# A change to a kernel

A Trainium2 kernel in Tile for eight cores. Each change is traced through the code before it is run; then its result is given, and at the end why.

## The inputs

From the reference program:

~~~python
kernel_name = 'mk_sandwich_d2_jaxref_r8_517e64'
~~~

The reference program's inputs, by name, type and shape, before any split over the cores:

~~~text
L0_attn_x: bfloat16 [4, 1024, 128]
L0_attn_Wq: bfloat16 [128, 128]
L0_attn_bq: bfloat16 [128]
L0_attn_Wk: bfloat16 [128, 128]
L0_attn_bk: bfloat16 [128]
L0_attn_Wv: bfloat16 [128, 128]
L0_attn_bv: bfloat16 [128]
L0_attn_Wo: bfloat16 [128, 128]
L0_attn_bo: bfloat16 [128]
L0_ffn_Wg: bfloat16 [16, 128]
L0_ffn_W1: bfloat16 [16, 128, 128]
L0_ffn_W2: bfloat16 [16, 64, 128]
L0_ffn_Ws1: bfloat16 [128, 256]
L0_ffn_Ws2: bfloat16 [128, 128]
L1_attn_norm_w: bfloat16 [128]
L1_attn_skip_w: bfloat16 [256, 128]
L1_attn_in_w: bfloat16 [256, 128]
L1_attn_conv_w: bfloat16 [256, 1, 4]
L1_attn_conv_b: bfloat16 [256]
L1_attn_Wd1: bfloat16 [64, 256]
L1_attn_Wd2_w: bfloat16 [256, 64]
L1_attn_Wd2_b: bfloat16 [256]
L1_attn_WB: bfloat16 [16, 256]
L1_attn_WC: bfloat16 [16, 256]
L1_attn_A_log: bfloat16 [256, 16]
L1_attn_W_D: bfloat16 [256]
L1_attn_out_w: bfloat16 [128, 256]
L1_ffn_gate_w: bfloat16 [8, 128]
L1_ffn_w1: bfloat16 [8, 341, 128]
L1_ffn_w2: bfloat16 [8, 341, 128]
L1_ffn_w3: bfloat16 [8, 128, 341]
~~~

## The kernel

This version passes the check below. Parts that the changes do not touch are left out, as marked.

~~~python
import numpy as np
from concourse import mybir
import concourse.bass as bass
from concourse.libnrt import PhysicalAddress, get_dma_mask_from_physical, logical_to_physical_core_id
dt = mybir.dt
AF = mybir.ActivationFunctionType
OP = mybir.AluOpType
F32, F16, BF, I32 = dt.float32, dt.float16, dt.bfloat16, dt.int32
EPS = 1e-5
HID = 341
HT = (114, 114, 113)
WOWN = 2 * 342 + 384
def input_shard_spec():
    chip = ("core_a", "core_b", "hbm")
    return {
        "L0_attn_x": (("core_a", "core_b"), "hbm", None),
        "L1_attn_skip_w": ("hbm", None),
        "L1_attn_Wd2_w": ("hbm", None),
        "L1_attn_Wd2_b": ("hbm",),
        "L1_attn_A_log": ("hbm", None),
        "L1_attn_W_D": ("hbm",),
        "L1_attn_out_w": (None, "hbm"),
# ... lines 23 to 43 left out
def _phys(arm, r):
    return logical_to_physical_core_id(arm.logical - arm.logical % 8 + r, arm.node_id_4, trn_type="TRN2")
def _engines(mask):
    return [e for e in range(16) if mask >> e & 1]
def _bits(es):
    return sum(1 << e for e in es)
def kernel(tc, ins, outs):
    nc = tc.nc
    V, S, G, T, SY = nc.vector, nc.scalar, nc.gpsimd, nc.tensor, nc.sync
    POOL = mybir.EngineType.Pool
# ... lines 54 to 62 left out
    def bc(ap, shape):
        return ap.to_broadcast(shape)
    import contextlib
    with contextlib.ExitStack() as es:
        ET = mybir.EngineType
        es.enter_context(tc.manual_schedule(engines={ET.PE, ET.Activation, ET.DVE, ET.Pool}))
        W = es.enter_context(tc.sbuf_pool(name="w", bufs=1))
        st = es.enter_context(tc.sbuf_pool(name="st", bufs=2))
        def wt(shape, d, name):
            return W.tile(shape, d, name=name)
        EXPLN = "natural_log_exp_and_others"
# ... lines 74 to 81 left out
        x0 = wt([128, 4, 128], BF, "x0")
        tv = lambda ap: ap.rearrange("p (q t) -> p t q", t=4)
# ... lines 84 to 87 left out
        S.dma_start(out=ke[:], in_=early_d[:, :])
# ... lines 89 to 123 left out
        sel16, sel8 = kl[:, 2296:3320], kl[:, 3320:4344]
# ... lines 125 to 140 left out
        wcol = wt([128, 3], BF, "wcol")
# ... lines 142 to 156 left out
        fin = wt([128, 4, 128], BF, "fin")
        gath = wt([128, 2, 8, 256], BF, "gath")
# ... lines 159 to 161 left out
        ident32 = wt([128, 128], F32, "ident32")
        bqkf = wt([128, 2], F32, "bqkf")
        cT16 = wt([128, 512], F16, "cT16")
# ... lines 165 to 168 left out
        cc = es.enter_context(tc.collective(
            replica_groups=[list(range(8))],
            shared_outs=[wall[:], s_peer[:], xfull[:], ysum[:], gath[:]],
            sems=6))
# ... lines 173 to 192 left out
        def aggr(b6, name="mv"):
            mv = st.tile([128, 4, 2], F32, name=name)
            for t in range(4):
                V.bn_aggr(mv[:, t, :], b6[:, t, :])
            return mv
        def stats(src):
            b6 = st.tile([128, 4, 6], F32, name="b6")
            for t in range(4):
                V.bn_stats(b6[:, t, :], src(t))
            return aggr(b6)
        def rstd(mv, scale=1.0, col=0):
            lv = st.tile([128, 4], F32, name="lv")
            rr = st.tile([128, 4], F32, name="rr%d" % col)
            S.activation(lv[:], mv[:, :, 1], AF.Ln, bias=epsc[:, col : col + 1], scale=scale)
            S.activation(rr[:], lv[:], AF.Exp, scale=-0.5)
            return rr
        def neg_mr(e, mv, r, name):
            o = st.tile([128, 4], F32, name=name)
            if e is V:
                V.scalar_tensor_tensor(o[:], mv[:, :, 0], -1.0, r, OP.mult, OP.mult)
            else:
                G.tensor_tensor(o[:], mv[:, :, 0], r, OP.mult)
                G.tensor_scalar(o[:], o[:], -1.0, None, OP.mult)
            return o
        shift = wt([128, 4], F32, "shift")
        def post(o_ps, x_prev, name, acc, eps_col=0):
            mv = stats(lambda t: o_ps[:, t, :])
            r = rstd(mv, col=eps_col)
            xn = W.tile([128, 4, 128], F32, name=name)
            b6 = st.tile([128, 4, 6], F32, name="b6")
            for t in range(5):
                if t < 4:
                    V.scalar_tensor_tensor(xn[:, t, :], o_ps[:, t, :], r[:, t : t + 1], x_prev[:, t, :], OP.mult, OP.add)
                if t:
                    V.bn_stats(b6[:, t - 1, :], xn[:, t - 1, :])
            mv2 = aggr(b6, "mv2")
            nm = neg_mr(G, mv, r[:], "nmacc")
            if acc == 0:
                G.tensor_copy(shift[:], nm[:])
            else:
                G.tensor_tensor(shift[:], shift[:], nm[:], OP.add)
            return xn, mv2
        TORD = (0, 1, 2, 3)
        def normed(x, nm, r, out_, plan=((0, V), (2, S), (3, G), (1, V))):
            for t, e in plan:
                if e is S:
                    S.activation(out_[:, t, :], x[:, t, :], AF.Identity, bias=nm[:, t : t + 1], scale=r[:, t : t + 1])
                else:
                    e.tensor_scalar(out_[:, t, :], x[:, t, :], r[:, t : t + 1], nm[:, t : t + 1], OP.mult, OP.add)
        with tc.psum_pool(name="p1", bufs=1) as P1, tc.sbuf_pool(name="wk1", bufs=2) as wk:
            def trp(d=F16):
                return P1.tile([128, 1024] if d != F32 else [128, 512], d, name="tr", tag="tr", bufs=2)
            def mmp(shape):
                return P1.tile(shape, F32, name="mm", tag="mm", bufs=6)
            def warm(n):
                z = mmp([128, 512])
                for _ in range(n):
                    T.matmul(z[:], lhsT=zero[:, 0:128], rhs=zero[:, 128:640], start=True, stop=True)
            warm(8)
            mv = stats(lambda t: x0[:, t, :])
# ... lines 253 to 255 left out
            r = rstd(mv)
            nm = neg_mr(V, mv, r[:], "nm")
            xh = wk.tile([128, 4, 128], F16, name="xh")
            normed(x0, nm, r, xh, ((0, V), (1, S), (2, V), (3, V)))
# ... lines 260 to 268 left out
            for t in TORD:
                T.transpose(p[:, t * 128 : (t + 1) * 128], xh[:, t, :], ident)
            xT = wk.tile([128, 512], F16, name="xT")
# ... lines 272 to 279 left out
            def feat(i, z):
                ee = wk.tile([128, 512], F32, name="fe")
                rr = wk.tile([128, 512], F32, name="fr")
                S.activation(ee[:], z[:], AF.Exp, bias=bqk[:, i : i + 1])
                V.tensor_scalar(rr[:], z[:], bqkf[:, i : i + 1], 0.0, OP.add, OP.max)
                o = wk.tile([128, 512], F16, name="qk%d" % i)
                V.scalar_tensor_tensor(o[:], ee[:], 1.0, rr[:], OP.min, OP.add)
                return o
# ... lines 288 to 293 left out
            vt = wk.tile([128, 4, 128], F16, name="vt")
            S.activation(vt[:], zv[:], AF.Copy, scale=1.0 / 16)
            S.activation(wT[:, 3, :], pw[:, 384:512], AF.Copy, scale=16.0)
            qx = wk.tile([128, 4, 512], F16, name="qx")
# ... lines 298 to 302 left out
            kt = wk.tile([128, 4, 128], F16, name="kt")
# ... lines 304 to 307 left out
            ssb = wk.tile([128, 3, 128], F16, name="ssb")
            oT = mmp([128, 512])
            cm4 = bc(cmask.unsqueeze(1), [128, 4, 128])
            KIND = "DAPDADPDAPDADADD"
            def scores(n):
                c, g = divmod(n, 4)
                sc = mmp([128, 4, 128])
                T.matmul(sc[:], lhsT=kT[32 * g : 32 * g + 32, c * 128 : (c + 1) * 128],
                         rhs=qx[32 * g : 32 * g + 32, :, c * 128 : (c + 1) * 128], start=True, stop=True)
                sm = wk.tile([128, 4, 128], F16, name="sm", bufs=8)
                if KIND[n] == "D":
                    V.tensor_tensor(sm[:], sc[:], cm4, OP.mult)
                else:
                    sf = wk.tile([128, 4, 128], F16, name="sf", bufs=6)
                    S.activation(sf[:], sc[:], AF.Copy)
                    (G if KIND[n] == "P" else V).tensor_tensor(sm[:], sf[:], cm4, OP.mult)
                return sm
            def values(n, sm):
                c, g = divmod(n, 4)
                for hh in range(4):
                    T.matmul(oT[32 * g : 32 * g + 32, c * 128 : (c + 1) * 128], lhsT=vexp[:, c, g, hh, :],
                             rhs=sm[:, hh, :], start=(c == 0 and hh == 0), stop=False, skip_group_check=True)
# ... lines 330 to 336 left out
            for n in range(4, 20, 2):
# ... lines 338 to 340 left out
                values(n - 4, sms[n - 4])
# ... lines 342 to 348 left out
            spre = wk.tile([128, 128], F16, name="spre")
            V.tensor_scalar(spre[:], s_peer[:], flag[:, 0:1], None, OP.mult)
            for c in range(1, 4):
                T.matmul(oT[:, c * 128 : (c + 1) * 128], lhsT=ssb[:, c - 1, :], rhs=qT[:, c * 128 : (c + 1) * 128],
                         start=False, stop=False, skip_group_check=True)
            T.matmul(oT[:], lhsT=spre[:], rhs=qT[:], start=False, stop=True, skip_group_check=True)
            oTs = wk.tile([128, 512], F16, name="oTs")
# ... lines 356 to 365 left out
            wgT = wt([128, 24], F32, "wgT")
# ... lines 367 to 369 left out
            for k in range(2):
                p = P1.tile([128, 1024], BF, name="mm", tag="mm", bufs=6)
# ... lines 372 to 374 left out
            p3 = trp(BF)
# ... lines 376 to 379 left out
            x1, mv = post(ao, x0, "x1", 0)
            S.activation(wown[:, 342 : 342 + HID], wp[1][:, 0:HID], AF.Copy)
            S.activation(wown[0:114, 684:940], p3[0:114, 0:256], AF.Copy)
            r = rstd(mv)
            nm = neg_mr(V, mv, r[:], "nm")
            xh = wk.tile([128, 4, 128], F32, name="xh32")
            normed(x1, nm, r, xh)
            S.activation(wown[0:113, 940:1068], p3[0:113, 256:384], AF.Copy)
            pp = [trp(F32), trp(F32)]
            for t in TORD:
                T.transpose(pp[t // 2][:, t % 2 * 128 : t % 2 * 128 + 128], xh[:, t, :], ident32[:])
            xT = wk.tile([128, 512], F16, name="xT")
            xT32 = wt([128, 512], F32, "xT32")
            V.tensor_copy(tv(xT32[:])[:, 0:2, :], pp[0][:, 0:256].rearrange("p (t q) -> p t q", t=2))
            S.activation(tv(xT32[:])[:, 2:4, :], pp[1][:, 0:256].rearrange("p (t q) -> p t q", t=2), AF.Copy)
            S.activation(tv(xT[:])[:, 0:2, :], pp[0][:, 0:256].rearrange("p (t q) -> p t q", t=2), AF.Copy)
            V.tensor_copy(tv(xT[:])[:, 2:4, :], pp[1][:, 0:256].rearrange("p (t q) -> p t q", t=2))
# ... lines 397 to 405 left out
            def router(lg, E, full):
                m8 = st.tile([128, 4, 8], F32, name="m8")
                for t in range(4):
                    V.max(m8[:, t, :], lg[:, t, :])
                d = st.tile([128, 4, E], F32, name="rd")
                e_ = st.tile([128, 4, E], F32, name="re")
                k_ = st.tile([128, 4, E], F32, name="rk")
                V.tensor_tensor(d[:], lg[:], bc(m8[:, :, 0:1], [128, 4, E]), OP.subtract)
                S.activation(e_[:], d[:], AF.Exp)
                S.preload_act_table_set("silu_and_others")
                V.tensor_tensor(k_[:], lg[:], bc(m8[:, :, 1:2], [128, 4, E]), OP.is_ge)
                em = st.tile([128, 4, E], F32, name="rem")
                V.tensor_tensor(em[:], e_[:], k_[:], OP.mult)
                den = st.tile([128, 4], F32, name="rden")
                V.reduce_sum(den[:], (e_ if full else em)[:], axis=mybir.AxisListType.X)
                V.reciprocal(den[:], den[:])
                cwt = st.tile([128, 4, E], F16, name="rcw")
                V.tensor_tensor(cwt[:], em[:], bc(den[:].unsqueeze(2), [128, 4, E]), OP.mult)
                return cwt
            lg = mmp([128, 4, 16])
            for t in range(4):
                T.matmul(lg[:, t, :], lhsT=tv(xT32[:])[:, t, :], rhs=wgT[:, 0:16], start=t == 0, stop=t == 3, skip_group_check=True)
            mo = mmp([128, 4, 128])
            def updown(j):
                gp, up = mmp([128, 512]), mmp([128, 512])
                if j == 8:
                    lhs = (ws1[:, 128:256], ws1[:, 0:128])
                else:
                    lhs = [w1[:, u, 2 * j : 2 * j + 2, :].rearrange("p a b -> p (a b)") for u in (1, 0)]
                T.matmul(gp[:], lhsT=lhs[0], rhs=xT[:], start=True, stop=True)
                T.matmul(up[:], lhsT=lhs[1], rhs=xT[:], start=True, stop=True)
                return gp, up
            def act(j, gp, up):
                sg = wk.tile([128, 512], F16, name="sg", bufs=4)
                S.activation(sg[:], gp[:], AF.Silu)
                if j < 8:
                    cb_ = mmp([128, 512])
                    T.matmul(cb_[:], lhsT=sel16[:, j * 128 : (j + 1) * 128], rhs=cT16[:], start=True, stop=True)
                    sg2 = wk.tile([128, 512], F16, name="sg2", bufs=4)
                    if j in (1, 3, 5):
                        cs = wk.tile([128, 512], F16, name="cs", bufs=4)
                        S.activation(cs[:], cb_[:], AF.Copy)
                        G.tensor_tensor(sg2[:], sg[:], cs[:], OP.mult)
                    else:
                        V.tensor_tensor(sg2[:], cb_[:], sg[:], OP.mult)
                    sg = sg2
                hT = wk.tile([128, 512], F16, name="hT", bufs=4)
                return sg, hT
            def down(j, hT):
                rw = ws2[:] if j == 8 else w2[:, j, :]
                for t in range(4):
                    T.matmul(mo[:, t, :], lhsT=tv(hT[:])[:, t, :], rhs=rw, start=(j == 8 and t == 0),
                             stop=(j == 7 and t == 3), skip_group_check=True)
            gu = {8: updown(8), 0: updown(0)}
            cwt = router(lg, 16, True)
# ... lines 461 to 463 left out
            V.tensor_copy(seq_(cT16[0:16, :]), tmaj(p[0:16, 0:512]))
            seq = (8, 0, 1, 2, 3, 4, 5, 6, 7)
            hts = {}
            def finish_h(n):
                up, sg, hT = hts[n]
                V.tensor_tensor(hT[:], up[:], sg[:], OP.mult)
            for n in range(11):
                if n < 9:
                    j = seq[n]
                    gp, up = gu.pop(j)
                    sg, hT = act(j, gp, up)
                    hts[n] = (up, sg, hT)
                if 1 <= n <= 9:
                    finish_h(n - 1)
                if n >= 1 and n + 1 < 9:
                    gu[seq[n + 1]] = updown(seq[n + 1])
                if n >= 2:
                    down(seq[n - 2], hts[n - 2][2])
# ... lines 482 to 491 left out
            x2, mv = post(mo, x1, "x2", 1)
            S.activation(inT[:, 1].rearrange("p a b -> p (a b)"), pin[1][:, 0:512], AF.Copy)
            p = P1.tile([128, 1024], BF, name="mm", tag="mm", bufs=6)
# ... lines 495 to 503 left out
            r = rstd(mv, scale=1.0 + EPS, col=1)
            nm = neg_mr(V, mv, r[:], "nm")
            xh = wk.tile([128, 4, 128], F16, name="xh")
            normed(x2, nm, r, xh)
            p = trp()
            for t in TORD:
# ... lines 510 to 526 left out
            r3 = rstd(mv)
# ... lines 528 to 535 left out
            nm3 = neg_mr(G, mv, r3[:], "nm3")
            xh3 = wt([128, 4, 128], F32, "xh3")
            for t in range(4):
                G.tensor_scalar(xh3[:, t, :], x2[:, t, :], r3[:, t : t + 1], nm3[:, t : t + 1], OP.mult, OP.add)
            cc.wait_inc(sem_w, inc, acquire=[wall[:]])
        with tc.psum_pool(name="p2", bufs=1, reuse_waits="tile") as P2, tc.sbuf_pool(name="wk2", bufs=2, reuse_waits="tile") as wk:
            def db():
                return P2.tile([128, 1024], F32, name="db", tag="db", bufs=2)
            def xb_():
                return P2.tile([128, 1024], F32, name="xb", tag="xb", bufs=1)
            def mm2(o, lhs, src, first=True, last=True):
                for h in range(2):
                    T.matmul(o[:, h * 512 : (h + 1) * 512], lhsT=lhs, rhs=src(h), start=first, stop=last, skip_group_check=True)
            def warm(n):
                z = db()
                for _ in range(n):
                    T.matmul(z[:, 0:512], lhsT=zero[:, 0:128], rhs=zero[:, 128:640], start=True, stop=True)
# ... lines 553 to 571 left out
            for b in range(2):
                q = P2.tile([128, 1024], F32, name="yps", tag="yps", bufs=1) if b else db()
# ... lines 574 to 584 left out
            def dpsum(j):
                dps[j] = db()
                if j < 4:
                    for _ in range(2):
                        T.matmul(dps[j][:, 0:512], lhsT=zero[:, 0:128], rhs=zero[:, 128:640], start=True, stop=True, skip_group_check=True)
                mm2(dps[j], sel_all[:, j * 128 : (j + 1) * 128], lambda h: delta[:, hs(h)])
            def decay(j):
                ab[j] = wk.tile([128, 1024], F32, name="ab", bufs=5)
                S.activation(ab[j][:], dps[j][:], AF.Exp, scale=aneg[:, j : j + 1])
            def xpsum(j, o):
                mm2(o, sel_all[:, j * 128 : (j + 1) * 128], lambda h: dx[:, hs(h)])
            def xcopy(j):
                o = xb_()
                xpsum(j, o)
                xb[j] = wk.tile([128, 1024], F16, name="xbs", bufs=4)
                S.activation(xb[j][:], o[:], AF.Copy)
            def inject(e, j):
                bb[j] = wk.tile([128, 1024], F16, name="bb", bufs=5)
                e.tensor_tensor(bb[j][:], xb[j][:], rep[0][:], OP.mult)
            def project(e, j):
                pr[j] = wk.tile([128, 1024], F16, name="pr", bufs=4)
                e.tensor_tensor(pr[j][:], hh[j][:], rep[1][:], OP.mult)
            def reduce(j):
                mm2(yps, rbig[:, 120 - 8 * j : 248 - 8 * j], lambda h: pr[j][:, hs(h)], j == 0, j == 15)
            POOL_BB = {2, 3, 5, 7, 9, 11, 13, 15}
            POOL_PR = {0, 1, 2, 4, 5, 6, 8, 9, 10, 12, 13, 14}
            o, q = db(), xb_()
            ab[0] = wk.tile([128, 1024], F32, name="ab", bufs=5)
            bb[0] = wk.tile([128, 1024], F16, name="bb", bufs=5)
            hh[0] = wk.tile([128, 1024], F16, name="hh", bufs=4)
# ... lines 615 to 626 left out
            bb[1] = wk.tile([128, 1024], F16, name="bb", bufs=5)
            V.tensor_tensor(bb[1][:], q[:], rep[0][:], OP.mult)
            dpsum(3)
            xcopy(2)
            decay(3)
            S.activation(rep[1][:], ro[1][:], AF.Copy, scale=1.0 / 64)
            yps = P2.tile([128, 1024], F32, name="yps", tag="yps", bufs=1)
            xcopy(3)
            inject(G, 2)
            inject(G, 3)
            for j in range(16):
# ... lines 638 to 641 left out
                if j:
                    hh[j] = wk.tile([128, 1024], F16, name="hh", bufs=4)
                if j and j + 3 in POOL_BB:
                    inject(G, j + 3)
                if j == 0:
# ... lines 647 to 652 left out
                if 2 <= j < 14 and j + 2 not in POOL_BB:
# ... lines 654 to 671 left out
            wdf = wt([128, 1], F32, "wdf")
            G.tensor_scalar(wdf[:], wcol[:, 1:2], 1.0 / 4096, None, OP.mult)
            pr15 = wk.tile([128, 1024], F16, name="pr", bufs=4)
            yg = wk.tile([128, 1024], F16, name="yg")
            yg2 = wk.tile([128, 1024], F16, name="yg2")
# ... lines 677 to 679 left out
            for h in range(2):
                V.scalar_tensor_tensor(yg[:, hs(h)], xs[:, 0, hs(h)], wdf[:, 0:1], yps[:, hs(h)], OP.mult, OP.add)
                V.tensor_tensor(yg2[:, hs(h)], yg[:, hs(h)], gate[:, hs(h)], OP.mult)
                o = P2.tile([128, 4, 128], F32, name="db", tag="db", bufs=2)
# ... lines 684 to 689 left out
        with tc.psum_pool(name="p3", bufs=1, reuse_waits="tile") as P3, tc.sbuf_pool(name="wk3", bufs=2, reuse_waits="tile") as wk:
            def mm3(shape, d=F32):
                return P3.tile(shape, d, name="m3", tag="m3", bufs=7)
            def warm(n):
                z = mm3([128, 512])
                for _ in range(n):
                    T.matmul(z[:], lhsT=zero[:, 0:128], rhs=zero[:, 128:640], start=True, stop=True)
            warm(32)
            zz = wt([128, 4, 128], F32, "zz")
            zq_ = wk.tile([128, 4, 128], F32, name="zq")
# ... lines 700 to 708 left out
            x3, mv = post(zz, x2, "x3", 2, 2)
            r = rstd(mv)
            S.preload_act_table_set("silu_and_others")
            nm = neg_mr(V, mv, r[:], "nm")
            x4 = wt([128, 4, 128], F32, "x4")
            normed(x3, nm, r, x4)
            pp = [mm3([128, 512]), mm3([128, 512])]
            for t in TORD:
                T.transpose(pp[t // 2][:, t % 2 * 128 : t % 2 * 128 + 128], x4[:, t, :], ident32[:])
            xT = wk.tile([128, 512], F16, name="xT")
            V.tensor_copy(tv(xT32[:])[:, 0:2, :], pp[0][:, 0:256].rearrange("p (t q) -> p t q", t=2))
            S.activation(tv(xT32[:])[:, 2:4, :], pp[1][:, 0:256].rearrange("p (t q) -> p t q", t=2), AF.Copy)
            S.activation(tv(xT[:])[:, 0:2, :], pp[0][:, 0:256].rearrange("p (t q) -> p t q", t=2), AF.Copy)
            V.tensor_copy(tv(xT[:])[:, 2:4, :], pp[1][:, 0:256].rearrange("p (t q) -> p t q", t=2))
            lg = mm3([128, 4, 8])
            for t in range(4):
                T.matmul(lg[:, t, :], lhsT=tv(xT32[:])[:, t, :], rhs=gwT, start=t == 0, stop=t == 3, skip_group_check=True)
            fo = P3.tile([128, 4, 128], F32, name="fo", tag="fo", bufs=1)
            def gatep(n):
                e, i = divmod(n, 3)
                h1 = mm3([128, 512])
                T.matmul(h1[0 : HT[i], :], lhsT=wall[:, e, i * 114 : i * 114 + HT[i]], rhs=xT[:], start=True, stop=True)
                return h1
            xrs = {}
            rsb = wt([128, 6, 512], F16, "rsb")
            def route(e):
                if e >= 2:
                    xr = wk.tile([128, 512], F16, name="xr", bufs=3)
# ... lines 737 to 741 left out
                xr = wk.tile([128, 512], F16, name="xr", bufs=3)
# ... lines 743 to 747 left out
            def upp(n):
                e, i = divmod(n, 3)
                h2 = mm3([128, 512])
                T.matmul(h2[0 : HT[i], :], lhsT=wall[:, e, 342 + i * 114 : 342 + i * 114 + HT[i]], rhs=(xrs[e] if e else xT)[:], start=True, stop=True)
                return h2
            def fdown(n, ac):
                e, i = divmod(n, 3)
                m = HT[i]
                for t in range(4):
                    T.matmul(fo[:, t, :], lhsT=tv(ac[0:m, :])[:, t, :], rhs=wall[0:m, e, 684 + i * 128 : 684 + (i + 1) * 128],
                             start=(n == 0 and t == 0), stop=(n == 23 and t == 3), skip_group_check=True)
# ... lines 759 to 761 left out
            m8 = st.tile([128, 4, 8], F32, name="m8")
            for t in range(4):
                V.max(m8[:, t, :], lg[:, t, :])
            d_ = st.tile([128, 4], F32, name="d_")
            th = st.tile([128, 4], F32, name="th")
            w2_ = st.tile([128, 4], F32, name="w2_")
            k1_ = st.tile([128, 4, 8], F32, name="k1_")
            k2_ = st.tile([128, 4, 8], F32, name="k2_")
            cwt = st.tile([128, 4, 8], F16, name="rcw8")
# ... lines 771 to 783 left out
            LAG = 4
            acs = {}
            for n in range(24 + LAG):
                if n < 24:
                    e, i = divmod(n, 3)
                    m = HT[i]
                    sg = wk.tile([128, 512], F16, name="sg", bufs=4)
                    S.activation(sg[0:m, :], h1s.pop(n)[0:m, :], AF.Silu)
                    h2 = h2s.pop(n) if n in h2s else upp(n)
                    ac = wk.tile([128, 512], F16, name="hT", bufs=LAG + 2)
# ... lines 794 to 799 left out
                    if e == 0:
                        a2 = wk.tile([128, 512], F16, name="hT2", bufs=3)
# ... lines 802 to 811 left out
            mv = stats(lambda t: fo[:, t, :])
            r = rstd(mv)
            nm = neg_mr(V, mv, r[:], "nm")
            V.tensor_tensor(nm[:], nm[:], shift[:], OP.add)
            yv = wt([128, 4, 128], F32, "yv")
            incs = []
            for t in range(4):
                V.scalar_tensor_tensor(yv[:, t, :], fo[:, t, :], r[:, t : t + 1], x3[:, t, :], OP.mult, OP.add)
                if t % 2:
                    S.activation(fin[:, t, :], yv[:, t, :], AF.Identity, bias=nm[:, t : t + 1])
                    incs.append(cc.remote_dma_broadcast_einops(
                        gath[:, t // 2], fin[:, t - 1 : t + 1, :].rearrange("p a b -> p (a b)"), remote_sem=sem_g[t // 2], repeat="R p f -> S p R f"))
                else:
                    V.tensor_scalar(fin[:, t, :], yv[:, t, :], nm[:, t : t + 1], None, OP.add)
# ... lines 826 to 831 left out
~~~

## The check

Each version is built for the chip and then run in the instruction-level simulator with its race detector on. The run must end, and the outputs must be finite and agree with the reference within bounds. A version can fail by a data race, a semaphore race, a deadlock, NaN or inf, wrong values, a read of memory that it has not written, or a refusal by the build. The simulator fills memory that was never written with NaN and refuses most reads of bytes that still belong to an earlier tile. Tile gives a tile its slot at its first write; tiles of one tag take their slots in the order in which the code first writes them, while other ready work may be reordered; a deadlock over slots is found when the kernel is built.

## Change 1, to the kernel above

~~~diff
--- before.py
+++ after.py
@@ -190,55 +190,59 @@
                         dsts=[bass.Dst(d, rid=pa.rid, pnc=pa.pnc, write_sem=sem.sem)],
                         alu_op=bass.HOSTGEN_ALU_COPY))
                 cc.remote_dma_fused(tr)
-        def aggr(b6, name="mv"):
-            mv = st.tile([128, 4, 2], F32, name=name)
-            for t in range(4):
-                V.bn_aggr(mv[:, t, :], b6[:, t, :])
+        GRP = ((0, 1), (2, 3))
+        shift = wt([128, 4], F32, "shift")
+        def stats(src, ts):
+            b6 = st.tile([128, 2, 6], F32, name="b6", bufs=4)
+            mv = st.tile([128, 2, 2], F32, name="mv", bufs=6)
+            for k, t in enumerate(ts):
+                V.bn_stats(b6[:, k, :], src(t))
+            for k in range(2):
+                V.bn_aggr(mv[:, k, :], b6[:, k, :])
             return mv
-        def stats(src):
-            b6 = st.tile([128, 4, 6], F32, name="b6")
-            for t in range(4):
-                V.bn_stats(b6[:, t, :], src(t))
-            return aggr(b6)
         def rstd(mv, scale=1.0, col=0):
-            lv = st.tile([128, 4], F32, name="lv")
-            rr = st.tile([128, 4], F32, name="rr%d" % col)
+            lv = st.tile([128, 2], F32, name="lv", bufs=4)
+            rr = st.tile([128, 2], F32, name="rr", bufs=8)
             S.activation(lv[:], mv[:, :, 1], AF.Ln, bias=epsc[:, col : col + 1], scale=scale)
             S.activation(rr[:], lv[:], AF.Exp, scale=-0.5)
             return rr
-        def neg_mr(e, mv, r, name):
-            o = st.tile([128, 4], F32, name=name)
+        def neg_mr(e, mv, r):
+            o = st.tile([128, 2], F32, name="nm", bufs=8)
             if e is V:
-                V.scalar_tensor_tensor(o[:], mv[:, :, 0], -1.0, r, OP.mult, OP.mult)
+                V.scalar_tensor_tensor(o[:], mv[:, :, 0], -1.0, r[:], OP.mult, OP.mult)
             else:
-                G.tensor_tensor(o[:], mv[:, :, 0], r, OP.mult)
+                G.tensor_tensor(o[:], mv[:, :, 0], r[:], OP.mult)
                 G.tensor_scalar(o[:], o[:], -1.0, None, OP.mult)
             return o
-        shift = wt([128, 4], F32, "shift")
-        def post(o_ps, x_prev, name, acc, eps_col=0):
-            mv = stats(lambda t: o_ps[:, t, :])
-            r = rstd(mv, col=eps_col)
+        def post(src, x_prev, name, acc, eps_col=0, **kw):
+            first = []
+            for ts in GRP:
+                mv = stats(src, ts)
+                first.append((mv, rstd(mv, col=eps_col)))
             xn = W.tile([128, 4, 128], F32, name=name)
-            b6 = st.tile([128, 4, 6], F32, name="b6")
-            for t in range(5):
-                if t < 4:
-                    V.scalar_tensor_tensor(xn[:, t, :], o_ps[:, t, :], r[:, t : t + 1], x_prev[:, t, :], OP.mult, OP.add)
-                if t:
-                    V.bn_stats(b6[:, t - 1, :], xn[:, t - 1, :])
-            mv2 = aggr(b6, "mv2")
-            nm = neg_mr(G, mv, r[:], "nmacc")
-            if acc == 0:
-                G.tensor_copy(shift[:], nm[:])
-            else:
-                G.tensor_tensor(shift[:], shift[:], nm[:], OP.add)
-            return xn, mv2
-        TORD = (0, 1, 2, 3)
-        def normed(x, nm, r, out_, plan=((0, V), (2, S), (3, G), (1, V))):
-            for t, e in plan:
-                if e is S:
-                    S.activation(out_[:, t, :], x[:, t, :], AF.Identity, bias=nm[:, t : t + 1], scale=r[:, t : t + 1])
+            res = []
+            for (mv, r), ts in zip(first, GRP):
+                for k, t in enumerate(ts):
+                    V.scalar_tensor_tensor(xn[:, t, :], src(t), r[:, k : k + 1], x_prev[:, t, :], OP.mult, OP.add)
+                mv2 = stats(lambda t: xn[:, t, :], ts)
+                res.append((mv2, rstd(mv2, **kw)))
+            for (mv, r), ts in zip(first, GRP):
+                nm = neg_mr(G, mv, r)
+                sl = shift[:, ts[0] : ts[0] + 2]
+                if acc == 0:
+                    G.tensor_copy(sl, nm[:])
                 else:
-                    e.tensor_scalar(out_[:, t, :], x[:, t, :], r[:, t : t + 1], nm[:, t : t + 1], OP.mult, OP.add)
+                    G.tensor_tensor(sl, sl, nm[:], OP.add)
+            return xn, res
+        def normed(x, res, out_, engines):
+            for (mv, r), ts in zip(res, GRP):
+                nm = neg_mr(V, mv, r)
+                for k, t in enumerate(ts):
+                    e = engines[t]
+                    if e is S:
+                        S.activation(out_[:, t, :], x[:, t, :], AF.Identity, bias=nm[:, k : k + 1], scale=r[:, k : k + 1])
+                    else:
+                        e.tensor_scalar(out_[:, t, :], x[:, t, :], r[:, k : k + 1], nm[:, k : k + 1], OP.mult, OP.add)
         with tc.psum_pool(name="p1", bufs=1) as P1, tc.sbuf_pool(name="wk1", bufs=2) as wk:
             def trp(d=F16):
                 return P1.tile([128, 1024] if d != F32 else [128, 512], d, name="tr", tag="tr", bufs=2)
@@ -249,14 +253,15 @@
                 for _ in range(n):
                     T.matmul(z[:], lhsT=zero[:, 0:128], rhs=zero[:, 128:640], start=True, stop=True)
             warm(8)
-            mv = stats(lambda t: x0[:, t, :])
+            res = []
+            for ts in GRP:
+                mv = stats(lambda t: x0[:, t, :], ts)
+                res.append((mv, rstd(mv)))
             G.tensor_copy(bqkf[:], bqk[:])
             hmaskf = wt([128, 4], F32, "hmaskf")
             G.tensor_copy(hmaskf[:], hmask)
-            r = rstd(mv)
-            nm = neg_mr(V, mv, r[:], "nm")
             xh = wk.tile([128, 4, 128], F16, name="xh")
-            normed(x0, nm, r, xh, ((0, V), (1, S), (2, V), (3, V)))
+            normed(x0, res, xh, (V, S, V, V))
             G.tensor_copy(ident32[:], ident)
             wT = wt([128, 4, 128], BF, "wT")
             p = trp(BF)
@@ -266,7 +271,7 @@
             pw = p
             warm(3)
             p = trp()
-            for t in TORD:
+            for t in range(4):
                 T.transpose(p[:, t * 128 : (t + 1) * 128], xh[:, t, :], ident)
             xT = wk.tile([128, 512], F16, name="xT")
             V.tensor_copy(seq_(xT[:]), tmaj(p[:, 0:512]))
@@ -338,6 +343,10 @@
                 if n < 16:
                     sms.append(scores(n))
                     sms.append(scores(n + 1))
+                if n == 18:
+                    for c in range(1, 4):
+                        T.matmul(oT[:, c * 128 : (c + 1) * 128], lhsT=ssb[:, c - 1, :], rhs=qT[:, c * 128 : (c + 1) * 128],
+                                 start=False, stop=False, skip_group_check=True)
                 values(n - 4, sms[n - 4])
                 values(n - 3, sms[n - 3])
                 if n == 4:
@@ -348,9 +357,6 @@
             cc.wait_inc(sem_s, 16, acquire=[s_peer[:]])
             spre = wk.tile([128, 128], F16, name="spre")
             V.tensor_scalar(spre[:], s_peer[:], flag[:, 0:1], None, OP.mult)
-            for c in range(1, 4):
-                T.matmul(oT[:, c * 128 : (c + 1) * 128], lhsT=ssb[:, c - 1, :], rhs=qT[:, c * 128 : (c + 1) * 128],
-                         start=False, stop=False, skip_group_check=True)
             T.matmul(oT[:], lhsT=spre[:], rhs=qT[:], start=False, stop=True, skip_group_check=True)
             oTs = wk.tile([128, 512], F16, name="oTs")
             S.activation(oTs[:, 0:256], oT[:, 0:256], AF.Copy)
@@ -363,7 +369,7 @@
             p = trp(BF)
             T.transpose(p[:, 0:16], wg[:], identb[0:16, 0:16])
             T.transpose(p[:, 16:24], gw[:], identb[0:8, 0:8])
-            wgT = wt([128, 24], F32, "wgT")
+            wgT = wt([128, 24], BF, "wgT")
             S.activation(wgT[:], p[:, 0:24], AF.Copy)
             gwT = wgT[:, 16:24]
             wp = []
@@ -372,28 +378,33 @@
                 for i in range(3):
                     T.transpose(p[:, i * 114 : i * 114 + HT[i]], wn[0 : HT[i], k, i, :], identb[0 : HT[i], 0 : HT[i]])
                 wp.append(p)
-            p3 = trp(BF)
+            p3 = P1.tile([128, 1024], BF, name="mm", tag="mm", bufs=6)
             for i in range(3):
                 T.transpose(p3[0 : HT[i], i * 128 : (i + 1) * 128], w3n[:, i * 114 : i * 114 + HT[i]], identb[:])
             S.activation(wown[:, 0:HID], wp[0][:, 0:HID], AF.Copy)
             warm(10)
-            x1, mv = post(ao, x0, "x1", 0)
+            x1, res = post(lambda t: ao[:, t, :], x0, "x1", 0)
+            S.preload_act_table_set("silu_and_others")
+            xh = wk.tile([128, 4, 128], F32, name="xh32")
+            normed(x1, res, xh, (V, S, V, S))
+            def hilo(pp, xT, xlo):
+                for g in range(2):
+                    ps = pp[g][:, 0:256].rearrange("p (t q) -> p t q", t=2)
+                    S.activation(tv(xT[:])[:, 2 * g : 2 * g + 2, :], ps, AF.Copy)
+                    V.tensor_tensor(tv(xlo[:])[:, 2 * g : 2 * g + 2, :], ps, tv(xT[:])[:, 2 * g : 2 * g + 2, :], OP.subtract)
+            def logits(lg, xT, xlo, w):
+                for t in range(4):
+                    T.matmul(lg[:, t, :], lhsT=tv(xT[:])[:, t, :], rhs=w, start=t == 0, stop=False, skip_group_check=True)
+                    T.matmul(lg[:, t, :], lhsT=tv(xlo[:])[:, t, :], rhs=w, start=False, stop=t == 3, skip_group_check=True)
+            pp = [trp(F32), trp(F32)]
+            for t in range(4):
+                T.transpose(pp[t // 2][:, t % 2 * 128 : t % 2 * 128 + 128], xh[:, t, :], ident32[:])
+            xT = wk.tile([128, 512], F16, name="xT")
+            xlo = wk.tile([128, 512], F16, name="xlo")
+            hilo(pp, xT, xlo)
             S.activation(wown[:, 342 : 342 + HID], wp[1][:, 0:HID], AF.Copy)
             S.activation(wown[0:114, 684:940], p3[0:114, 0:256], AF.Copy)
-            r = rstd(mv)
-            nm = neg_mr(V, mv, r[:], "nm")
-            xh = wk.tile([128, 4, 128], F32, name="xh32")
-            normed(x1, nm, r, xh)
             S.activation(wown[0:113, 940:1068], p3[0:113, 256:384], AF.Copy)
-            pp = [trp(F32), trp(F32)]
-            for t in TORD:
-                T.transpose(pp[t // 2][:, t % 2 * 128 : t % 2 * 128 + 128], xh[:, t, :], ident32[:])
-            xT = wk.tile([128, 512], F16, name="xT")
-            xT32 = wt([128, 512], F32, "xT32")
-            V.tensor_copy(tv(xT32[:])[:, 0:2, :], pp[0][:, 0:256].rearrange("p (t q) -> p t q", t=2))
-            S.activation(tv(xT32[:])[:, 2:4, :], pp[1][:, 0:256].rearrange("p (t q) -> p t q", t=2), AF.Copy)
-            S.activation(tv(xT[:])[:, 0:2, :], pp[0][:, 0:256].rearrange("p (t q) -> p t q", t=2), AF.Copy)
-            V.tensor_copy(tv(xT[:])[:, 2:4, :], pp[1][:, 0:256].rearrange("p (t q) -> p t q", t=2))
             inc = cc.remote_dma_broadcast_einops(wall[:], wown[:], remote_sem=sem_w, repeat="R p f -> S p R f")
             G.memset(cT16[:].bitcast(F32), 0.0)
             G.memset(cT8[:].bitcast(F32), 0.0)
@@ -403,30 +414,11 @@
             for i in range(2):
                 for k in range(4):
                     G.tensor_scalar(inwk[:, i, k, :], inw[:, i, :], cw4f[:, i, k : k + 1], 1.0, OP.mult, OP.mult)
-            def router(lg, E, full):
-                m8 = st.tile([128, 4, 8], F32, name="m8")
-                for t in range(4):
-                    V.max(m8[:, t, :], lg[:, t, :])
-                d = st.tile([128, 4, E], F32, name="rd")
-                e_ = st.tile([128, 4, E], F32, name="re")
-                k_ = st.tile([128, 4, E], F32, name="rk")
-                V.tensor_tensor(d[:], lg[:], bc(m8[:, :, 0:1], [128, 4, E]), OP.subtract)
-                S.activation(e_[:], d[:], AF.Exp)
-                S.preload_act_table_set("silu_and_others")
-                V.tensor_tensor(k_[:], lg[:], bc(m8[:, :, 1:2], [128, 4, E]), OP.is_ge)
-                em = st.tile([128, 4, E], F32, name="rem")
-                V.tensor_tensor(em[:], e_[:], k_[:], OP.mult)
-                den = st.tile([128, 4], F32, name="rden")
-                V.reduce_sum(den[:], (e_ if full else em)[:], axis=mybir.AxisListType.X)
-                V.reciprocal(den[:], den[:])
-                cwt = st.tile([128, 4, E], F16, name="rcw")
-                V.tensor_tensor(cwt[:], em[:], bc(den[:].unsqueeze(2), [128, 4, E]), OP.mult)
-                return cwt
             lg = mmp([128, 4, 16])
-            for t in range(4):
-                T.matmul(lg[:, t, :], lhsT=tv(xT32[:])[:, t, :], rhs=wgT[:, 0:16], start=t == 0, stop=t == 3, skip_group_check=True)
+            logits(lg, xT, xlo, wgT[:, 0:16])
             mo = mmp([128, 4, 128])
-            def updown(j):
+            h0, hts = {}, {}
+            def front(j):
                 gp, up = mmp([128, 512]), mmp([128, 512])
                 if j == 8:
                     lhs = (ws1[:, 128:256], ws1[:, 0:128])
@@ -434,51 +426,64 @@
                     lhs = [w1[:, u, 2 * j : 2 * j + 2, :].rearrange("p a b -> p (a b)") for u in (1, 0)]
                 T.matmul(gp[:], lhsT=lhs[0], rhs=xT[:], start=True, stop=True)
                 T.matmul(up[:], lhsT=lhs[1], rhs=xT[:], start=True, stop=True)
-                return gp, up
-            def act(j, gp, up):
                 sg = wk.tile([128, 512], F16, name="sg", bufs=4)
                 S.activation(sg[:], gp[:], AF.Silu)
-                if j < 8:
-                    cb_ = mmp([128, 512])
-                    T.matmul(cb_[:], lhsT=sel16[:, j * 128 : (j + 1) * 128], rhs=cT16[:], start=True, stop=True)
-                    sg2 = wk.tile([128, 512], F16, name="sg2", bufs=4)
-                    if j in (1, 3, 5):
-                        cs = wk.tile([128, 512], F16, name="cs", bufs=4)
-                        S.activation(cs[:], cb_[:], AF.Copy)
-                        G.tensor_tensor(sg2[:], sg[:], cs[:], OP.mult)
-                    else:
-                        V.tensor_tensor(sg2[:], cb_[:], sg[:], OP.mult)
-                    sg = sg2
-                hT = wk.tile([128, 512], F16, name="hT", bufs=4)
-                return sg, hT
-            def down(j, hT):
+                h0[j] = wk.tile([128, 512], F16, name="h0", bufs=5)
+                return lambda: V.tensor_tensor(h0[j][:], up[:], sg[:], OP.mult)
+            def weigh(j):
+                cb_ = mmp([128, 512])
+                T.matmul(cb_[:], lhsT=sel16[:, j * 128 : (j + 1) * 128], rhs=cT16[:], start=True, stop=True)
+                hts[j] = wk.tile([128, 512], F16, name="hT", bufs=4)
+                if j in (1, 3, 5):
+                    cs = wk.tile([128, 512], F16, name="cs", bufs=3)
+                    S.activation(cs[:], cb_[:], AF.Copy)
+                    G.tensor_tensor(hts[j][:], h0[j][:], cs[:], OP.mult)
+                else:
+                    V.tensor_tensor(hts[j][:], cb_[:], h0[j][:], OP.mult)
+            def down(j):
+                hT = h0[8] if j == 8 else hts[j]
                 rw = ws2[:] if j == 8 else w2[:, j, :]
                 for t in range(4):
                     T.matmul(mo[:, t, :], lhsT=tv(hT[:])[:, t, :], rhs=rw, start=(j == 8 and t == 0),
                              stop=(j == 7 and t == 3), skip_group_check=True)
-            gu = {8: updown(8), 0: updown(0)}
-            cwt = router(lg, 16, True)
+            m8 = st.tile([128, 4, 8], F32, name="m8")
+            d, th, k_, em, e_ = (st.tile([128, 4, 16], F32, name=n) for n in ("rd", "rth", "rk", "rem", "re"))
+            den = st.tile([128, 4], F32, name="rden")
+            cwt = st.tile([128, 4, 16], F16, name="rcw")
+            for t in range(4):
+                V.max(m8[:, t, :], lg[:, t, :])
+            V.tensor_tensor(d[:], lg[:], bc(m8[:, :, 0:1], [128, 4, 16]), OP.subtract)
+            S.activation(th[:], d[:], AF.Tanh, scale=0.5)
+            V.tensor_tensor(k_[:], lg[:], bc(m8[:, :, 1:2], [128, 4, 16]), OP.is_ge)
+            f8 = front(8)
+            V.tensor_scalar(em[:], th[:], -1.0, 1.0, OP.mult, OP.add)
+            f8()
+            V.reciprocal(em[:], em[:])
+            V.scalar_tensor_tensor(e_[:], th[:], 1.0, em[:], OP.add, OP.mult)
+            f0 = front(0)
+            V.reduce_sum(den[:], e_[:], axis=mybir.AxisListType.X)
+            V.tensor_tensor(em[:], e_[:], k_[:], OP.mult)
+            V.reciprocal(den[:], den[:])
+            f0()
+            V.tensor_tensor(cwt[:], em[:], bc(den[:].unsqueeze(2), [128, 4, 16]), OP.mult)
+            f1 = front(1)
             p = trp()
             for t in range(4):
                 T.transpose(p[0:16, t * 128 : (t + 1) * 128], cwt[:, t, :], ident)
+            f1()
             V.tensor_copy(seq_(cT16[0:16, :]), tmaj(p[0:16, 0:512]))
-            seq = (8, 0, 1, 2, 3, 4, 5, 6, 7)
-            hts = {}
-            def finish_h(n):
-                up, sg, hT = hts[n]
-                V.tensor_tensor(hT[:], up[:], sg[:], OP.mult)
-            for n in range(11):
-                if n < 9:
-                    j = seq[n]
-                    gp, up = gu.pop(j)
-                    sg, hT = act(j, gp, up)
-                    hts[n] = (up, sg, hT)
-                if 1 <= n <= 9:
-                    finish_h(n - 1)
-                if n >= 1 and n + 1 < 9:
-                    gu[seq[n + 1]] = updown(seq[n + 1])
-                if n >= 2:
-                    down(seq[n - 2], hts[n - 2][2])
+            f2 = front(2)
+            down(8)
+            weigh(0)
+            f2()
+            for j in range(3, 11):
+                if j < 8:
+                    f = front(j)
+                if j - 2 < 8:
+                    weigh(j - 2)
+                if j < 8:
+                    f()
+                down(j - 3)
             S.preload_act_table_set(EXPLN)
             inT = wt([128, 2, 4, 128], F16, "inT")
             pin = []
@@ -489,7 +494,7 @@
                 pin.append(p)
             warm(8)
             S.activation(inT[:, 0].rearrange("p a b -> p (a b)"), pin[0][:, 0:512], AF.Copy)
-            x2, mv = post(mo, x1, "x2", 1)
+            x2, res = post(lambda t: mo[:, t, :], x1, "x2", 1, scale=1.0 + EPS, col=1)
             S.activation(inT[:, 1].rearrange("p a b -> p (a b)"), pin[1][:, 0:512], AF.Copy)
             p = P1.tile([128, 1024], BF, name="mm", tag="mm", bufs=6)
             T.transpose(p[:, 0:128], skw[:], identb[:])
@@ -501,12 +506,10 @@
             skT = wt([128, 128], BF, "skT")
             outT = wt([128, 128], BF, "outT")
             pm = p
-            r = rstd(mv, scale=1.0 + EPS, col=1)
-            nm = neg_mr(V, mv, r[:], "nm")
             xh = wk.tile([128, 4, 128], F16, name="xh")
-            normed(x2, nm, r, xh)
+            normed(x2, res, xh, (V, S, V, G))
             p = trp()
-            for t in TORD:
+            for t in range(4):
                 T.transpose(p[:, t * 128 : (t + 1) * 128], xh[:, t, :], ident)
             nwf = wt([128, 1], F32, "nwf")
             G.tensor_copy(nwf[:], wcol[:, 2:3])
@@ -524,7 +527,7 @@
                     V.tensor_copy(wrep[:, i, b], bc(pm[:, 256 + 32 * i + 16 * b : 272 + 32 * i + 16 * b].unsqueeze(1), [128, 8, 16]))
             ael = wt([128, 16], F32, "ael")
             S.activation(ael[:], pm[:, 320:336], AF.Exp)
-            r3 = rstd(mv)
+            r3 = [(mv, rstd(mv)) for mv, _ in res]
             wdT = wt([128, 2, 128], F16, "wdT")
             V.tensor_copy(wdT[:], pd[:])
             V.tensor_copy(skT[:], pm[:, 0:128])
@@ -533,10 +536,13 @@
             cc.wait_inc(sem_x, 16, acquire=[xfull[:]])
             aneg = wt([128, 16], F32, "aneg")
             G.tensor_scalar(aneg[:], ael[:], -1.0, None, OP.mult)
-            nm3 = neg_mr(G, mv, r3[:], "nm3")
             xh3 = wt([128, 4, 128], F32, "xh3")
-            for t in range(4):
-                G.tensor_scalar(xh3[:, t, :], x2[:, t, :], r3[:, t : t + 1], nm3[:, t : t + 1], OP.mult, OP.add)
+            for (mv, r), ts in zip(r3, GRP):
+                nm = neg_mr(G, mv, r)
+                for k, t in enumerate(ts):
+                    G.tensor_scalar(xh3[:, t, :], x2[:, t, :], r[:, k : k + 1], nm[:, k : k + 1], OP.mult, OP.add)
+            wdf = wt([128, 1], F32, "wdf")
+            G.tensor_scalar(wdf[:], wcol[:, 1:2], 1.0 / 4096, None, OP.mult)
             cc.wait_inc(sem_w, inc, acquire=[wall[:]])
         with tc.psum_pool(name="p2", bufs=1, reuse_waits="tile") as P2, tc.sbuf_pool(name="wk2", bufs=2, reuse_waits="tile") as wk:
             def db():
@@ -606,8 +612,8 @@
                 e.tensor_tensor(pr[j][:], hh[j][:], rep[1][:], OP.mult)
             def reduce(j):
                 mm2(yps, rbig[:, 120 - 8 * j : 248 - 8 * j], lambda h: pr[j][:, hs(h)], j == 0, j == 15)
-            POOL_BB = {2, 3, 5, 7, 9, 11, 13, 15}
-            POOL_PR = {0, 1, 2, 4, 5, 6, 8, 9, 10, 12, 13, 14}
+            POOL_BB = {3, 5, 7, 9, 11, 13, 15}
+            POOL_PR = {0, 1, 2, 4, 5, 6, 8, 9, 10, 12, 13}
             o, q = db(), xb_()
             ab[0] = wk.tile([128, 1024], F32, name="ab", bufs=5)
             bb[0] = wk.tile([128, 1024], F16, name="bb", bufs=5)
@@ -627,23 +633,27 @@
             bb[1] = wk.tile([128, 1024], F16, name="bb", bufs=5)
             V.tensor_tensor(bb[1][:], q[:], rep[0][:], OP.mult)
             dpsum(3)
-            xcopy(2)
+            q = xb_()
+            xpsum(2, q)
+            bb[2] = wk.tile([128, 1024], F16, name="bb", bufs=5)
+            hh[1] = wk.tile([128, 1024], F16, name="hh", bufs=4)
+            V.tensor_tensor_scan(hh[1][:], ab[1][:], bb[1][:], 0.0, OP.mult, OP.add)
+            V.tensor_tensor(bb[2][:], q[:], rep[0][:], OP.mult)
+            S.activation(rep[1][:], ro[1][:], AF.Copy, scale=1.0 / 64)
             decay(3)
-            S.activation(rep[1][:], ro[1][:], AF.Copy, scale=1.0 / 64)
             yps = P2.tile([128, 1024], F32, name="yps", tag="yps", bufs=1)
             xcopy(3)
-            inject(G, 2)
             inject(G, 3)
             for j in range(16):
                 if 1 <= j < 13:
                     dpsum(j + 3)
                     decay(j + 3)
                     xcopy(j + 3)
-                if j:
+                if j > 1:
                     hh[j] = wk.tile([128, 1024], F16, name="hh", bufs=4)
                 if j and j + 3 in POOL_BB:
                     inject(G, j + 3)
-                if j == 0:
+                if j < 2:
                     pass
                 elif j < 15:
                     V.tensor_tensor_scan(hh[j][:], ab[j][:], bb[j][:], 0.0, OP.mult, OP.add)
@@ -669,8 +679,6 @@
                     warm(4)
             warm(3)
             reduce(14)
-            wdf = wt([128, 1], F32, "wdf")
-            G.tensor_scalar(wdf[:], wcol[:, 1:2], 1.0 / 4096, None, OP.mult)
             pr15 = wk.tile([128, 1024], F16, name="pr", bufs=4)
             yg = wk.tile([128, 1024], F16, name="yg")
             yg2 = wk.tile([128, 1024], F16, name="yg2")
@@ -706,23 +714,18 @@
                 else:
                     G.tensor_scalar(zz[:, t, :], xh3[:, t, :], 1.0 / 4096, 1.0, OP.mult, OP.mult)
                     G.tensor_tensor(zz[:, t, :], zz[:, t, :], zq_[:, t, :], OP.add)
-            x3, mv = post(zz, x2, "x3", 2, 2)
-            r = rstd(mv)
+            x3, res = post(lambda t: zz[:, t, :], x2, "x3", 2, 2)
             S.preload_act_table_set("silu_and_others")
-            nm = neg_mr(V, mv, r[:], "nm")
             x4 = wt([128, 4, 128], F32, "x4")
-            normed(x3, nm, r, x4)
+            normed(x3, res, x4, (V, S, V, S))
             pp = [mm3([128, 512]), mm3([128, 512])]
-            for t in TORD:
+            for t in range(4):
                 T.transpose(pp[t // 2][:, t % 2 * 128 : t % 2 * 128 + 128], x4[:, t, :], ident32[:])
             xT = wk.tile([128, 512], F16, name="xT")
-            V.tensor_copy(tv(xT32[:])[:, 0:2, :], pp[0][:, 0:256].rearrange("p (t q) -> p t q", t=2))
-            S.activation(tv(xT32[:])[:, 2:4, :], pp[1][:, 0:256].rearrange("p (t q) -> p t q", t=2), AF.Copy)
-            S.activation(tv(xT[:])[:, 0:2, :], pp[0][:, 0:256].rearrange("p (t q) -> p t q", t=2), AF.Copy)
-            V.tensor_copy(tv(xT[:])[:, 2:4, :], pp[1][:, 0:256].rearrange("p (t q) -> p t q", t=2))
+            xlo = wk.tile([128, 512], F16, name="xlo")
+            hilo(pp, xT, xlo)
             lg = mm3([128, 4, 8])
-            for t in range(4):
-                T.matmul(lg[:, t, :], lhsT=tv(xT32[:])[:, t, :], rhs=gwT, start=t == 0, stop=t == 3, skip_group_check=True)
+            logits(lg, xT, xlo, gwT)
             fo = P3.tile([128, 4, 128], F32, name="fo", tag="fo", bufs=1)
             def gatep(n):
                 e, i = divmod(n, 3)
@@ -809,20 +812,25 @@
                 if n >= LAG:
                     fdown(n - LAG, acs.pop(n - LAG))
             S.preload_act_table_set(EXPLN)
-            mv = stats(lambda t: fo[:, t, :])
-            r = rstd(mv)
-            nm = neg_mr(V, mv, r[:], "nm")
-            V.tensor_tensor(nm[:], nm[:], shift[:], OP.add)
             yv = wt([128, 4, 128], F32, "yv")
             incs = []
-            for t in range(4):
-                V.scalar_tensor_tensor(yv[:, t, :], fo[:, t, :], r[:, t : t + 1], x3[:, t, :], OP.mult, OP.add)
-                if t % 2:
-                    S.activation(fin[:, t, :], yv[:, t, :], AF.Identity, bias=nm[:, t : t + 1])
-                    incs.append(cc.remote_dma_broadcast_einops(
-                        gath[:, t // 2], fin[:, t - 1 : t + 1, :].rearrange("p a b -> p (a b)"), remote_sem=sem_g[t // 2], repeat="R p f -> S p R f"))
-                else:
-                    V.tensor_scalar(fin[:, t, :], yv[:, t, :], nm[:, t : t + 1], None, OP.add)
+            last = []
+            for ts in GRP:
+                mv = stats(lambda t: fo[:, t, :], ts)
+                last.append((mv, rstd(mv)))
+            for u, ((mv, r), ts) in enumerate(zip(last, GRP)):
+                nm = neg_mr(V, mv, r)
+                for k, t in enumerate(ts):
+                    V.scalar_tensor_tensor(yv[:, t, :], fo[:, t, :], r[:, k : k + 1], x3[:, t, :], OP.mult, OP.add)
+                nm2 = st.tile([128, 2], F32, name="nm2")
+                V.tensor_tensor(nm2[:], nm[:], shift[:, ts[0] : ts[0] + 2], OP.add)
+                for k, t in enumerate(ts):
+                    if k:
+                        S.activation(fin[:, t, :], yv[:, t, :], AF.Identity, bias=nm2[:, k : k + 1])
+                    else:
+                        V.tensor_scalar(fin[:, t, :], yv[:, t, :], nm2[:, k : k + 1], None, OP.add)
+                incs.append(cc.remote_dma_broadcast_einops(
+                    gath[:, u], fin[:, 2 * u : 2 * u + 2, :].rearrange("p a b -> p (a b)"), remote_sem=sem_g[u], repeat="R p f -> S p R f"))
             orow = outs[0].rearrange("b n f -> (b n) f").rearrange("(r p u v) f -> p u r (v f)", r=8, p=128, u=2)
             for u in range(2):
                 cc.wait_inc(sem_g[u], incs[u], acquire=[gath[:, u]])
~~~

### Trace

1. Hunks in order.
   - Statistics helpers: `stats`, `rstd`, `neg_mr`, `post`, `normed` go from four-tile to two-tile groups; pool `st`, tags `b6` (4), `mv` (6), `lv` (4), `rr` (8), `nm` (8).
   - x0 norm: uses the groups; `TORD` goes.
   - Attention: the three `ssb` matmuls move to trip n == 18, before `values(14)`.
   - `wgT`: F32 becomes BF. `p3`: tag `tr` becomes `mm`.
   - x1 norm and logits: `xT32` is replaced by `xT` plus `xlo`; the silu table is loaded earlier.
   - MoE: `front`, `weigh`, `down`, with `h0` (5) replacing `sg2`; exp is formed from Tanh.
   - x2 norm and skip: `r3` becomes pairs; `wdf` moves earlier.
   - Scan: `bb[2]` and `hh[1]` are made before the loop; POOL sets shrink.
   - x3, final norm and broadcasts: regrouped.

2. Group statistics. `post` makes two `mv` in `first` and two in `res`, so four are live against six slots. Across calls: x0 uses 1–2, x1 3–6, x2 1–4, x3 5,6,1,2, the last norm 3–4. The x2 pair in 3–4 is last read by the `xh3` loop, which precedes the final norm in the code. `rr` takes 2, 4, 4, 2 (`r3`), 4, 2, each reused only after an earlier reader in program order. `nm` mixes Pool and Vector writers, at most four live against eight. No slot waits on a later instruction.

3. Indices. `r[:, k : k + 1]` uses k in 0..1 and `xn[:, t, :]` uses t from `ts`: t = 3 gives k = 1 in group (2, 3). `shift[:, ts[0] : ts[0] + 2]` gives columns 0–1 and 2–3. Both halves are copied at `acc == 0` before any add. Epsilon columns: x2's second rstd receives `scale=1.0 + EPS, col=1` through `kw`, and x3's first one `eps_col=2`, as the old calls did. The values agree.

4. Does the early `ssb` accumulation corrupt `oT`? At n = 18, values 0..13 have been issued. Each quadrant g got `start=True` at c = 0, which the Trainium skill's PSUM page says clears the whole bank's bits on that quadrant. For c = 3 and g = 2, 3 the columns are then unwritten, so the `ssb` matmul overwrites and sets bits, and `values(14)` and `values(15)` add. No start flag follows, since c = 3. The sum is unchanged. The writer of `ssb` is in left-out lines; the `if n == 4:` body lies among them, and the verdict does not use it.

5. `p3` on `mm`. A [128, 1024] BF tile is 2048 bytes, one bank. Live on six slots: `ao`, `wp[0]`, `wp[1]`, `p3`, the `warm` tile. The copies of `wp[1]` and `p3` into `wown` now follow `hilo` on Scalar, yet precede the first Silu and the broadcast from `wown`. `lg` has the sixth slot or the warm one. `pp` takes the two `tr` slots after the `wgT` tile has been copied out.

6. `hilo` and `logits`. Scalar reads `pp[g]` and writes `xT`; Vector then reads `pp[g]` and that `xT`, so the true dependency orders the two readers of one bank. Scalar on `pp[1]` beside Vector on `pp[0]` touches different banks. Vector has one PSUM input. In `lg`, t = 0 hi starts, t = 0 lo adds, t = 1 hi finds clear bits and overwrites, then lo adds; t = 3 lo stops. The remainder of an fp16 value is kept in fp16, so about 22 bits survive, with subnormal steps near 2^-24. `wg` is transposed through a BF PSUM tile, so BF `wgT` loses nothing. Is fp16 against bf16 a legal pair? The Trainium skill does not say; the printed code holds BF `wT` beside F16 `xT`, but their matmul is left out.

7. Tanh router. With h = tanh(d/2), (1 + h)/(1 − h) equals exp(d). Here d ≤ 0, so 1 − h lies in [1, 2] and the reciprocal is finite. `e_` uses `th + 1` times that reciprocal. For very negative d only a small absolute error arises. `den` sums all `e_` before `em` is overwritten by the masked product; the reduce reads `e_`, not `em`. The order closes. Tanh and Silu share the sigmoid-like region in time; the table named is loaded before, and a switch would cost time only.

8. MoE slots. `mo` is first written at `down(8)`. First writes on `mm`: `lg`, gp8, up8, gp0, up0, gp1 fill six; up1, gp2, up2, `mo` and cb0 take slots as they come free, and the last readers of the earlier tiles, `k_` for `lg`, then Silu 8, `f8()`, Silu 0 and `f0()`, are all earlier in code. Trip j = 3: gp3, up3, then cb1 in `weigh(1)`, then `f()`, then `down(0)`; live are `mo` and three others. Trip j = 6 has the same shape. Trip j = 9: `weigh(7)`, `down(6)`; j = 10: `down(7)` with stop. Every j from 0 to 7 is weighed before down.

9. `h0` with five slots: 8, 0, 1 are live up to `down(8)` and `weigh(0)`; 2 follows `weigh(0)` and 3 follows `weigh(1)`. `hT` holds two live of four. `cs` reaches Pool only through SBUF. No closure shares a loop variable: `front` binds `j`, `up`, `sg` per call.

10. Scan. `q = xb_()` for j = 2 reuses the single `xb` slot after Vector's `bb[1]` product, which is earlier. `bb[2]` is written before its scan at j = 2; `hh[1]` is scanned once, and trips j < 2 skip it. Removing 2 from `POOL_BB` alters no trip, since `j + 2 >= 4` and `j + 3 >= 4`. `rep[1]` still reads `ro[1]` before `yps` is first written. Removing 14 from `POOL_PR` should move its product to Vector, as with 3, 7 and 11; that branch is left out.

11. Other moves. `wdf` is produced on Pool after `nwf`, which already reads `wcol`; its reader comes later. `xT32` frees 2048 bytes in `w`, and `xlo` adds 2048 in `wk1` and `wk3`; `sg2` and one `cs` (5 KiB) give way to five `h0` (5 KiB). The final broadcast sends `fin[:, 2 * u : 2 * u + 2, :]` after both writers, and each `incs[u]` pairs with `sem_g[u]`.

12. No fault follows from the printed lines. The riskiest new access is the early `ssb` matmul into partially filled `oT`, closed by the c = 0 starts in all four quadrants. Remaining doubt sits in left-out lines and the mixed-dtype logits. The forecast is a pass.

Verdict before the run: it passes the check (chance of passing: 77 in 100).

### Result

The version passed the check.

## Why change 1 passed

A near version deadlocked:

~~~text
concourse.bass_interp.DeadlockException: Deadlock detected!
Tile xb_1582 (needed by I-1583, InstMatmult from kernel.py::553) is waiting for a slot of tag 'xb' (without tag= or offset=, a tile's tag is its name) of pool 'p2' (bufs=1); all of that tag's slots are held by xb_1574.
If the tiles on a line above must be live at the same time, raise bufs= for their tag or give some of them another tag.
Core 0, ins I-1584, InstMatmult from kernel.py::553 deadlocked waiting for instruction I-1583, InstMatmult from kernel.py::553 to start in instruction I-1584
[cut]
~~~

From that version to this one:

~~~diff
--- before.py
+++ after.py
@@ -459,5 +459,6 @@
             V.tensor_scalar(em[:], th[:], -1.0, 1.0, OP.mult, OP.add)
             f8()
-            V.scalar_tensor_tensor(e_[:], th[:], 1.0, em[:], OP.add, OP.divide)
+            V.reciprocal(em[:], em[:])
+            V.scalar_tensor_tensor(e_[:], th[:], 1.0, em[:], OP.add, OP.mult)
             f0 = front(0)
             V.reduce_sum(den[:], e_[:], axis=mybir.AxisListType.X)
@@ -636,5 +637,7 @@
             xpsum(2, q)
             bb[2] = wk.tile([128, 1024], F16, name="bb", bufs=5)
-            q2 = q
+            hh[1] = wk.tile([128, 1024], F16, name="hh", bufs=4)
+            V.tensor_tensor_scan(hh[1][:], ab[1][:], bb[1][:], 0.0, OP.mult, OP.add)
+            V.tensor_tensor(bb[2][:], q[:], rep[0][:], OP.mult)
             S.activation(rep[1][:], ro[1][:], AF.Copy, scale=1.0 / 64)
             decay(3)
@@ -647,9 +650,9 @@
                     decay(j + 3)
                     xcopy(j + 3)
-                if j:
+                if j > 1:
                     hh[j] = wk.tile([128, 1024], F16, name="hh", bufs=4)
                 if j and j + 3 in POOL_BB:
                     inject(G, j + 3)
-                if j == 0:
+                if j < 2:
                     pass
                 elif j < 15:
@@ -658,6 +661,4 @@
                     for h in range(2):
                         V.tensor_tensor_scan(hh[j][:, hs(h)], ab[j][:, hs(h)], bb[j][:, hs(h)], hh[j][:, 511:512] if h else 0.0, OP.mult, OP.add)
-                if j == 1:
-                    V.tensor_tensor(bb[2][:], q2[:], rep[0][:], OP.mult)
                 if 2 <= j < 14 and j + 2 not in POOL_BB:
                     inject(V, j + 2)
~~~

The place most open to breakage is the `xb` tag of pool `p2`, which has `bufs=1`. Its first writes follow the code order: `q = xb_()` with `xpsum(2, q)`, then the tile inside `xcopy(3)`. The second cannot take the slot until every reader of the first has finished.

In this version `V.tensor_tensor(bb[2][:], q[:], rep[0][:], OP.mult)` stands right after `xpsum(2, q)`, before `xcopy(3)`. The slot is released by an instruction that the code places before the next request. The `hh[1]` scan ahead of it reads `bb[1]`, written a few lines above, and `ab[1]`, whose writer is in left-out lines.

The near version kept the tile as `q2 = q` and read it only under `if j == 1:`, after that trip's scan. Before that read the code calls `xcopy(3)`, and then `xcopy(j + 3)` in the same trip. The message says that `xb_1582` waits for a slot of tag `xb` (`bufs=1`) held by `xb_1574`. The numbers fit the near version's code if tiles and instructions share one count: `q` is 1574, its two matmuls 1575 and 1576, the `bb[2]` tile 1577, the `rep[1]` copy 1578, the tile and activation of `decay(3)` 1579 and 1580, `yps` 1581, and the tile of `xcopy(3)` 1582, with its matmuls 1583 and 1584. So `xb_1574` is the tile of `xpsum(2, q)` and `xb_1582` that of `xcopy(3)`. The late reader cannot go first, although it runs on Vector and the waiter on the Tensor engine. It is the first write of `bb[2]`, and by the check's text tiles of one tag are first written in code order, so it stands behind `inject(G, 3)`, the first write of `bb[3]`, which needs the copy made by the waiting `xcopy(3)`.

The trace in hindsight. The forecast was right. Step 10 decided it, though briefly: it closed the `xb` slot's taking by `xpsum(2, q)`, but did not follow the slot on to `xcopy(3)`, whose release is the `bb[2]` product. Step 12 named "the early `ssb` matmul" as riskiest; the near version's deadlock lies in the single `xb` slot.

Step 4, "For c = 3 and g = 2, 3 the columns are then unwritten": at n == 18 the values issued are 0 to 13, and 14 and 15 are c = 3, g = 2, 3, so this recounts correctly.

Step 7's "sigmoid-like region in time" is a guess. Step 6's mixed-dtype doubt is settled for the build and simulator by the pass; on the chip it is not run. Steps 4, 6 and 10 leave branches to left-out lines.

To carry over. When a change holds a tile of a `bufs=1` tag across new code, check that its last reader is issued before the code's next first write of that tag.
